# A change to a kernel

A Trainium2 kernel in Tile for eight cores. Each change is traced through the code before it is run; then its result is given, and at the end why.

## The inputs

From the reference program:

~~~python
kernel_name = 'mk_seq_preln_d1_jaxref_r8_8e1583'
~~~

The reference program's inputs, by name, type and shape, before any split over the cores:

~~~text
L0_attn_x: bfloat16 [16, 256, 128]
L0_attn_Wq: bfloat16 [128, 128]
L0_attn_bq: bfloat16 [128]
L0_attn_Wk: bfloat16 [128, 128]
L0_attn_bk: bfloat16 [128]
L0_attn_Wv: bfloat16 [128, 128]
L0_attn_bv: bfloat16 [128]
L0_attn_Wo: bfloat16 [128, 128]
L0_attn_bo: bfloat16 [128]
L0_ffn_Wg: bfloat16 [128, 8]
L0_ffn_Ws1: bfloat16 [128, 256]
L0_ffn_Ws3: bfloat16 [128, 256]
L0_ffn_Ws2: bfloat16 [256, 128]
L0_ffn_We1: bfloat16 [8, 128, 256]
L0_ffn_We3: bfloat16 [8, 128, 256]
L0_ffn_We2: bfloat16 [8, 256, 128]
~~~

## The kernel

This version passes the check below.

~~~python
import numpy as np
from concourse import mybir
BF = mybir.dt.bfloat16
HF = mybir.dt.float16
F32 = mybir.dt.float32
ACT = mybir.ActivationFunctionType
OP = mybir.AluOpType
ET = mybir.EngineType
H, DH, S, D, FF, E = 16, 8, 256, 128, 256, 8
SCALE = 1.0 / float(np.sqrt(DH))
def input_shard_spec():
    return {"L0_attn_x": (("core_a", "core_b", "hbm"), None, None)}
def _constants():
    p = np.arange(128)
    t = np.arange(2)
    pos = (2 * p[None, :] + t[:, None]).reshape(-1).astype(np.float32)
    inv = (1.0 / 10000.0 ** (np.arange(0, DH, 2, dtype=np.float32) / DH)).astype(np.float32)
    pair = (p % 8) // 2
    freq = np.where(pair % 2 == 0, inv[0], inv[2]).astype(np.float32)
    ang = freq[:, None] * pos[None, :]
    sign = np.where(p % 2 == 0, -1.0, 1.0).astype(np.float32)
    mask = np.zeros((128, 4), np.float32)
    mask[p, (p % 32) // 8] = 1.0
    return np.concatenate([np.eye(128, dtype=np.float32), mask, np.cos(ang), np.sin(ang) * sign[:, None]],
                          axis=1).astype(np.float16)
def kernel(tc, ins, outs):
    nc = tc.nc
    V, A, G, T, SP = nc.vector, nc.scalar, nc.gpsimd, nc.tensor, nc.sync
    x = ins["L0_attn_x"]
    out = outs[0]
    cb_d = nc.inline_tensor(_constants(), name="cb_tab")
    with tc.sbuf_pool(name="const", bufs=1) as cp, tc.sbuf_pool(name="work", bufs=2) as wp, \
            tc.psum_pool(name="pM", bufs=2) as pM, tc.psum_pool(name="pA", bufs=1) as pA, \
            tc.manual_schedule(engines={ET.PE, ET.Activation, ET.DVE, ET.Pool, ET.SP}):
        xs = cp.tile([128, 2, 2, 128], BF, name="xs")
        cb = cp.tile([128, 132], HF, name="cb")
        rope = cp.tile([128, 2, 256], HF, name="rope")
        W = {n: cp.tile([128, 128], BF, name="W" + n) for n in "qkvo"}
        brow = cp.tile([128, 4, 128], BF, name="brow")
        Wg = cp.tile([128, 8], BF, name="Wg")
        W1 = cp.tile([128, 9, 256], BF, name="W1")
        W3 = cp.tile([128, 9, 256], BF, name="W3")
        W2 = cp.tile([128, 9, 2, 128], BF, name="W2")
        def ldx(s):
            SP.dma_start(out=xs[:, s], in_=x[s, :, :].rearrange("(p t) d -> p t d", t=2))
        def ldw(n):
            SP.dma_start(out=W[n][:], in_=ins["L0_attn_W" + n][:, :])
        ldx(0)
        SP.dma_start(out=cb[:], in_=cb_d[:, 0:132])
        ldw("k")
        ldw("q")
        SP.dma_start(out=rope[:].rearrange("p a b -> p (a b)"), in_=cb_d[:, 132:644])
        ldw("v")
        ldx(1)
        ident = cb[:, 0:128]
        warm = cp.tile([128, 128], BF, name="warm")
        tiny = cp.tile([128, 4], F32, name="tiny")
        eps = cp.tile([128, 1], F32, name="eps")
        ones = cp.tile([128, 256], HF, name="ones")
        mhalf = cp.tile([128, 2], F32, name="mhalf")
        va = cp.tile([128, 2, 2, 16, 9], HF, name="va")
        mask = cp.tile([128, 4, 256], HF, name="mask")
        Wsw = {n: cp.tile([128, 128], BF, name="Wsw" + n) for n in "kq"}
        bsw = cp.tile([128, 2, 128], BF, name="bsw")
        V.memset(brow[:, 0:2], 0.0)
        V.memset(brow[:, 2:4], 0.0)
        for i, n in enumerate("kq"):
            G.dma_start(out=brow[0:1, i], in_=ins["L0_attn_b" + n][:].unsqueeze(0))
        SP.dma_start(out=brow[0:1, 2], in_=ins["L0_attn_bv"][:].unsqueeze(0))
        ldw("o")
        SP.dma_start(out=brow[0:1, 3], in_=ins["L0_attn_bo"][:].unsqueeze(0))
        SP.dma_start(out=Wg[:], in_=ins["L0_ffn_Wg"][:, :])
        SP.dma_start(out=W1[:, 8], in_=ins["L0_ffn_Ws1"][:, :])
        SP.dma_start(out=W3[:, 8], in_=ins["L0_ffn_Ws3"][:, :])
        SP.dma_start(out=W2[:, 8], in_=ins["L0_ffn_Ws2"][:, :].rearrange("(p c) d -> p c d", c=2))
        for h in range(2):
            es = slice(4 * h, 4 * h + 4)
            SP.dma_start(out=W1[:, es], in_=ins["L0_ffn_We1"][es].rearrange("e d f -> d e f"))
            SP.dma_start(out=W3[:, es], in_=ins["L0_ffn_We3"][es].rearrange("e d f -> d e f"))
            SP.dma_start(out=W2[:, es], in_=ins["L0_ffn_We2"][es].rearrange("e (p c) d -> p e c d", c=2))
        V.memset(warm[:], 0.0)
        V.memset(tiny[:], 1.0)
        V.memset(eps[:], 1e-5)
        V.memset(bsw[:], 0.0)
        V.memset(ones[:], 1.0)
        V.memset(mhalf[:], -0.5)
        V.memset(va[:, :, :, :, 8], 1.0)
        A.activation(tiny[:, 2:3], tiny[:, 0:1], ACT.Sqrt)
        def swap_w(n, eng):
            d2 = Wsw[n][:].rearrange("p (a b) -> p a b", b=2)
            s2 = W[n][:].rearrange("p (a b) -> p a b", b=2)
            for b in range(2):
                eng.tensor_copy(d2[:, :, b], s2[:, :, 1 - b])
        bd = bsw[0:1].rearrange("p i (a b) -> p i a b", b=2)
        bs = brow[0:1, 0:2].rearrange("p i (a b) -> p i a b", b=2)
        for b in range(2):
            G.tensor_copy(bd[:, :, :, b], bs[:, :, :, 1 - b])
        swap_w("k", G)
        G.tensor_copy(mask[:], cb[:, 128:132].unsqueeze(2).to_broadcast([128, 4, 256]))
        def pm(name="pm"):
            return pM.tile([128, 512], F32, name="pm")
        warm4 = warm[:].unsqueeze(1).to_broadcast([128, 4, 128])
        gt = [cp.tile([128, 2, 16], F32, name="gt%d" % s) for s in range(2)]
        rp = [cp.tile([128, 2, 8], F32, name="rp%d" % s) for s in range(2)]
        wps = pm()
        def warmup(n):
            for _ in range(n):
                T.matmul(wps[:], warm[:], warm4, start=True, stop=True)
        warmup(6)
        acc = [pA.tile([128, 512], F32, name="acc%d" % s) for s in range(2)]
        xn = [cp.tile([128, 2, 128], HF, name="xn%d" % s) for s in range(2)]
        xnT = [cp.tile([128, 256], HF, name="xnT%d" % s) for s in range(2)]
        rot = {n: [cp.tile([128, 256], HF, name="rot%s%d" % (n, s)) for s in range(2)] for n in "kq"}
        qm = cp.tile([128, 4, 256], HF, name="qm")
        qz = cp.tile([128, 16, 256], HF, name="qz")
        mv1 = [cp.tile([128, 2, 2], F32, name="mv1%d" % s) for s in range(2)]
        rs1 = [cp.tile([128, 2], F32, name="rs1%d" % s) for s in range(2)]
        def stats1(s):
            mv, rs = mv1[s], rs1[s]
            st = wp.tile([128, 2, 6], F32, name="st1")
            for t in range(2):
                V.bn_stats(st[:, t], xs[:, s, t])
            for t in range(2):
                V.bn_aggr(mv[:, t], st[:, t])
            if s == 0:
                sd = wp.tile([128, 2], F32, name="sd")
                A.activation(sd[:], mv[:, :, 1], ACT.Sqrt, bias=eps[:])
                A.activation(tiny[:, 3:4], tiny[:, 0:1], ACT.Exp)
                V.reciprocal(rs[:], sd[:])
            else:
                ve = wp.tile([128, 2], F32, name="ve")
                V.tensor_scalar(ve[:], mv[:, :, 1], 1e-5, None, OP.add)
                G.tensor_tensor(rs[:], ve[:], mhalf[:], OP.pow)
        def norm1(s):
            for t in range(2):
                V.tensor_scalar(xn[s][:, t], xs[:, s, t], mv1[s][:, t, 0:1], rs1[s][:, t:t + 1], OP.subtract, OP.mult)
        def trans(src, dst, eng=None):
            p = pm()
            pb = p[:].bitcast(HF)
            for t in range(2):
                T.transpose(pb[:, t * 128:(t + 1) * 128], src(t), ident)
            if eng is A:
                A.copy(dst[:], pb[:, 0:256])
            else:
                V.tensor_copy(dst[:], pb[:, 0:256])
        def xT(s):
            trans(lambda t: xn[s][:, t], xnT[s])
        pp = {}
        def proj_b(n, s):
            i = "kq".index(n)
            p = pp[n, s] = pm() if s else acc[1 - i]
            T.matmul(p[:, 0:256], brow[:, i], ones[:], start=True, stop=False, skip_group_check=True)
        def proj_s(n, s):
            T.matmul(pp[n, s][:, 256:512], bsw[:, "kq".index(n)], ones[:], start=False, stop=False,
                     skip_group_check=True)
        def proj_w(n, s):
            p = pp[n, s]
            T.matmul(p[:, 0:256], W[n][:], xnT[s][:], start=False, stop=True, skip_group_check=True)
            T.matmul(p[:, 256:512], Wsw[n][:], xnT[s][:], start=False, stop=True, skip_group_check=True)
        rr = {}
        kc = cp.tile([128, 512], HF, name="kc")
        def ropem(n, s, a, b):
            if (n, s) not in rr:
                rr[n, s] = wp.tile([128, 2, 256], HF, name="r")
            r = rr[n, s]
            pv_ = (kc if (n, s) == ("k", 0) else pp[n, s])[:].rearrange("p (h c) -> p h c", h=2)
            V.tensor_tensor(r[:, :, a:b], pv_[:, :, a:b], rope[:, :, a:b], OP.mult)
        def ropea(n, s, a, b):
            r = rr[n, s]
            V.tensor_tensor(rot[n][s][:, a:b], r[:, 0, a:b], r[:, 1, a:b], OP.add)
        def qmask(jp):
            V.tensor_tensor(qm[:, 2 * jp:2 * jp + 2],
                            rot["q"][0][:].unsqueeze(1).to_broadcast([128, 2, 256]),
                            mask[:, 2 * jp:2 * jp + 2], OP.mult)
        def qgroup(g):
            r = slice(32 * g, 32 * g + 32)
            V.tensor_tensor(qz[r, 4 * g:4 * g + 4], rot["q"][1][r].unsqueeze(1).to_broadcast([32, 4, 256]),
                            mask[r], OP.mult)
        def vproj(s, eng=None):
            p = pm()
            for t in range(2):
                o = p[:, t * 128:(t + 1) * 128]
                T.matmul(o, ones[:, 0:128], brow[:, 2], start=(t == 0), stop=False, skip_group_check=True)
                T.matmul(o, xnT[s][:, t * 128:(t + 1) * 128], W["v"][:], start=False, stop=True,
                         skip_group_check=True)
            (A.copy if eng is A else V.tensor_copy)(
                va[:, s, :, :, 0:8], p[:, 0:256].rearrange("p (t h e) -> p t h e", t=2, h=16))
        oT = [cp.tile([128, 256], HF, name="oT%d" % s) for s in range(2)]
        xn2T = [cp.tile([128, 256], HF, name="xn2T%d" % s) for s in range(2)]
        xw = [cp.tile([128, 9, 256], BF, name="xw%d" % s) for s in range(2)]
        o_ = [cp.tile([128, 2, 16, 8], HF, name="o%d" % s) for s in range(2)]
        xn2 = [cp.tile([128, 2, 128], HF, name="xn2%d" % s) for s in range(2)]
        w = [cp.tile([128, 2, 8], HF, name="w%d" % s) for s in range(2)]
        wT = [cp.tile([16, 128], HF, name="wT%d" % s) for s in range(2)]
        wd = [nc.dram_tensor("wd%d" % s, [16, 128], HF) for s in range(2)]
        wB = [cp.tile([128, 2, 8, 128], HF, name="wB%d" % s) for s in range(2)]
        outsb = cp.tile([128, 2, 2, 128], BF, name="outsb")
        every = [cp.tile([128, 8, n], BF, name="every%d" % i) for i, n in enumerate((256, 128, 128))]
        pv = [acc[s][:, 0:288].rearrange("p (t h e) -> p t h e", t=2, h=16) for s in range(2)]
        st2 = {}
        def resid(p, s, t, first, stop):
            T.matmul(p, ident, xs[:, s, t], start=first, stop=False, skip_group_check=True)
            T.matmul(p, ones[:, 0:128], brow[:, 3], start=False, stop=False, skip_group_check=True)
            T.matmul(p, oT[s][:, t * 128:(t + 1) * 128], W["o"][:], start=False, stop=stop, skip_group_check=True)
        def m_rec(s):
            rc = wp.tile([128, 2, 16], F32, name="rc")
            V.reciprocal(rc[:], pv[s][:, :, :, 8])
            st2["rc", s] = rc
        def m_norm(s):
            rc = st2["rc", s]
            V.tensor_tensor(o_[s][:], pv[s][:, :, :, 0:8], rc[:].unsqueeze(3).to_broadcast([128, 2, 16, 8]),
                            OP.mult)
        def m_oT(s, eng=None):
            trans(lambda t: o_[s][:, t].rearrange("p h e -> p (h e)"), oT[s], eng)
        y_ = {}
        def m_wo(s):
            y_[s] = pA.tile([128, 2, 128], F32, name="acc%d" % s)
            for t in range(2):
                resid(y_[s][:, t], s, t, t == 0, True)
        def m_stats(s):
            p = y_[s][:].rearrange("p t d -> p (t d)")
            mv = wp.tile([128, 2, 2], F32, name="mv2")
            st = wp.tile([128, 2, 6], F32, name="st2")
            for t in range(2):
                V.bn_stats(st[:, t], p[:, t * 128:(t + 1) * 128])
            for t in range(2):
                V.bn_aggr(mv[:, t], st[:, t])
            ve = wp.tile([128, 2], F32, name="ve")
            V.tensor_scalar(ve[:], mv[:, :, 1], 1e-5, None, OP.add)
            rs = wp.tile([128, 2], F32, name="rs2")
            G.tensor_tensor(rs[:], ve[:], mhalf[:], OP.pow)
            st2["mv", s] = (mv, rs)
        def m_xn2(s):
            p = y_[s][:].rearrange("p t d -> p (t d)")
            mv, rs = st2["mv", s]
            if s == 1:
                nm = wp.tile([128, 2], F32, name="nm")
                V.scalar_tensor_tensor(nm[:], mv[:, :, 0], -1.0, rs[:], OP.mult, OP.mult)
                for t in range(2):
                    A.activation(xn2[s][:, t], p[:, t * 128:(t + 1) * 128], ACT.Identity, bias=nm[:, t:t + 1],
                                 scale=rs[:, t:t + 1])
                return
            for t in range(2):
                V.tensor_scalar(xn2[s][:, t], p[:, t * 128:(t + 1) * 128], mv[:, t, 0:1], rs[:, t:t + 1],
                                OP.subtract, OP.mult)
        def m_x2T(s, eng=None):
            trans(lambda t: xn2[s][:, t], xn2T[s], eng)
            V.tensor_scalar(xw[s][:, 8], xn2T[s][:], 1.0 / 3.0, None, OP.mult)
        def m_gate(s):
            pg = pm()
            for t in range(2):
                T.matmul(pg[:, t * 8:(t + 1) * 8], xn2T[s][:, t * 128:(t + 1) * 128], Wg[:],
                         start=(t == 0), stop=True, skip_group_check=True)
            st2["g", s] = pg
        def m_top2(s):
            pg = st2["g", s]
            g8 = gt[s][:, :, 0:8]
            if s == 0:
                eg = wp.tile([128, 16], F32, name="eg")
                A.activation(eg[:], pg[:, 0:16], ACT.Exp, scale=-1.0)
                e1 = wp.tile([128, 16], F32, name="e1")
                V.tensor_scalar(e1[:], eg[:], 1.0, None, OP.add)
                V.reciprocal(g8, e1[:].rearrange("p (t e) -> p t e", t=2))
            else:
                z0 = wp.tile([128, 16], F32, name="z0")
                V.tensor_scalar(z0[:], pg[:, 0:16], 1e-20, None, OP.is_lt)
                z = wp.tile([128, 16], F32, name="eg")
                V.scalar_tensor_tensor(z[:], pg[:, 0:16], -1e-20, z0[:], OP.is_gt, OP.mult)
                x1 = wp.tile([128, 16], F32, name="e1")
                V.scalar_tensor_tensor(x1[:], z[:], 2e-20, pg[:, 0:16], OP.mult, OP.add)
                sg = wp.tile([128, 16], F32, name="sg")
                A.activation(sg[:], x1[:], ACT.Silu)
                rx = wp.tile([128, 16], F32, name="rx")
                V.reciprocal(rx[:], x1[:])
                V.tensor_tensor(g8, sg[:].rearrange("p (t e) -> p t e", t=2),
                                rx[:].rearrange("p (t e) -> p t e", t=2), OP.mult)
            m8 = wp.tile([128, 2, 8], F32, name="m8")
            for t in range(2):
                V.max(m8[:, t], gt[s][:, t, 0:8])
            V.tensor_copy(rp[s][:, :, 0:2], m8[:, :, 0:2])
            den = wp.tile([128, 2], F32, name="den")
            V.tensor_tensor(den[:], m8[:, :, 0], m8[:, :, 1], OP.add)
            rep = wp.tile([128, 2, 16], F32, name="rep")
            for t in range(2):
                V.match_replace(rep[:, t], rp[s][:, t], gt[s][:, t], 0.0)
            d3 = wp.tile([128, 2], F32, name="d3")
            V.tensor_scalar(d3[:], den[:], 3.0, None, OP.mult)
            df = wp.tile([128, 2, 8], F32, name="df")
            V.tensor_tensor(df[:], g8, rep[:, :, 0:8], OP.subtract)
            rd = wp.tile([128, 2], F32, name="rd")
            V.reciprocal(rd[:], d3[:])
            V.tensor_tensor(w[s][:], df[:], rd[:].unsqueeze(2).to_broadcast([128, 2, 8]), OP.mult)
        def m_wT(s):
            p = pm()
            pb = p[:].bitcast(HF)
            T.transpose(pb[0:16, 0:128], w[s][:].rearrange("p t e -> p (t e)"), ident)
            A.copy(wT[s][:], pb[0:16, 0:128])
            SP.dma_start(out=wd[s][:, :], in_=wT[s][:])
            SP.dma_start(out=wB[s][:].rearrange("p t e n -> p (t e n)"),
                         in_=wd[s][:, :].flatten().unsqueeze(0).to_broadcast([128, 2048]))
        def x_pool(s, e0, e1, eng):
            for t in range(2):
                eng.tensor_tensor(xw[s][:, e0:e1, t * 128:(t + 1) * 128], wB[s][:, t, e0:e1],
                                  xn2T[s][:, t * 128:(t + 1) * 128].unsqueeze(1).to_broadcast([128, e1 - e0, 128]),
                                  OP.mult)
        def m_xw(s, ep):
            pw = pM.tile([128, 2, 256], F32, name="pm")
            for ei in range(2):
                for t in range(2):
                    e = 2 * ep + ei
                    T.matmul(pw[:, ei, t * 128:(t + 1) * 128], w[s][:, t, e:e + 1].to_broadcast([128, 128]),
                             ident, start=True, stop=True, skip_group_check=True)
            V.tensor_tensor(xw[s][:, 2 * ep:2 * ep + 2], pw[:],
                            xn2T[s][:].unsqueeze(1).to_broadcast([128, 2, 256]), OP.mult)
        stats1(0)
        norm1(0)
        proj_b("k", 0)
        proj_b("q", 0)
        xT(0)
        swap_w("q", V)
        stats1(1)
        G.memset(qz[:], 0.0)
        for s in range(2):
            for i in range(8):
                G.memset(gt[s][:, :, 8 + i:9 + i], -1.0 - i)
                if i < 6:
                    G.memset(rp[s][:, :, 2 + i:3 + i], -1.0 - i)
        proj_s("k", 0)
        proj_s("q", 0)
        warmup(1)
        proj_w("k", 0)
        proj_w("q", 0)
        A.copy(kc[:], pp["k", 0][:])
        ropem("q", 0, 0, 256)
        ropem("k", 0, 0, 128)
        ropea("q", 0, 0, 256)
        ropea("k", 0, 0, 128)
        qmask(0)
        ropem("k", 0, 128, 256)
        ropea("k", 0, 128, 256)
        qmask(1)
        norm1(1)
        vproj(0, A)
        warmup(5)
        units = [(0, kt, [(4 * g + 2 * jp + j) for g in (2 * gp, 2 * gp + 1) for j in range(2)])
                 for jp in range(2) for kt in range(2) for gp in range(2)]
        units += [(1, kt, list(range(4 * g, 4 * g + 4))) for g in range(4) for kt in range(2)]
        with tc.psum_pool(name="pS", bufs=2) as pS:
            ps_ = {}
            pe_ = {}
            def score(i):
                s, kt, hs = units[i]
                ps = pS.tile([128, 4, 256], F32, name="ps")
                ks = slice(kt * 128, (kt + 1) * 128)
                for a in range(2):
                    h = hs[2 * a]
                    if s == 0:
                        r = slice(32 * (h // 4), 32 * (h // 4) + 32)
                        T.matmul(ps[:, 2 * a:2 * a + 2], rot["k"][0][r, ks], qm[r, h % 4:h % 4 + 2],
                                 start=True, stop=True, tile_position=(r.start, 0))
                    else:
                        T.matmul(ps[:, 2 * a:2 * a + 2], rot["k"][1][:, ks], qz[:, h:h + 2], start=True, stop=True)
                ps_[i] = ps
            def expo(i):
                pe = wp.tile([128, 4, 256], BF, name="pe", bufs=3)
                A.activation(pe[:], ps_[i][:], ACT.Exp, scale=SCALE)
                pe_[i] = pe
            def pvmm(i):
                s, kt, hs = units[i]
                for a, h in enumerate(hs):
                    for qt in range(2):
                        T.matmul(pv[s][:, qt, h], pe_[i][:, a, qt * 128:(qt + 1) * 128],
                                 va[:, s, kt, h], start=(i % 8 == 0 and a + qt == 0),
                                 stop=(kt == 1), skip_group_check=True)
            def filler(i, n=3):
                s = units[i][0]
                for _ in range(n):
                    T.matmul(acc[s][:, 288:512].rearrange("p (a b) -> p a b", b=112), warm[:],
                             warm[:, 0:112].unsqueeze(1).to_broadcast([128, 2, 112]),
                             start=False, stop=True, skip_group_check=True)
            def F(i, n=2):
                return lambda: filler(i, n)
            pre = {0: [lambda: warmup(2)], 1: [lambda: warmup(2)]}
            extra = {
                0: [lambda: xT(1)],
                1: [lambda: proj_b("k", 1), lambda: proj_s("k", 1), lambda: proj_w("k", 1),
                    lambda: ropem("k", 1, 0, 256), lambda: ropea("k", 1, 0, 256)],
                2: [lambda: proj_b("q", 1), lambda: proj_s("q", 1), lambda: proj_w("q", 1),
                    lambda: ropem("q", 1, 0, 256), lambda: ropea("q", 1, 0, 256), lambda: qgroup(0)],
                3: [lambda: vproj(1), lambda: qgroup(1)],
                4: [F(3), lambda: qgroup(2)],
                5: [F(4), lambda: qgroup(3)],
                6: [F(5)],
                7: [F(6)],
                8: [lambda: m_rec(0), lambda: m_norm(0), lambda: m_oT(0)],
                9: [lambda: m_wo(0), lambda: m_stats(0)],
                11: [lambda: m_xn2(0)],
                12: [lambda: m_x2T(0)],
                13: [lambda: m_gate(0)],
                14: [lambda: m_top2(0)],
                15: [lambda: m_wT(0), lambda: m_xw(0, 0)],
            }
            score(0)
            score(1)
            for i in range(16):
                expo(i)
                for f in pre.get(i, ()):
                    f()
                if i + 2 < 16:
                    score(i + 2)
                if i > 0:
                    pvmm(i - 1)
                for f in extra.get(i, ()):
                    f()
            pvmm(15)
        A.activation(tiny[:, 2:3], tiny[:, 0:1], ACT.Silu)
        order = [(0, 0, 256, (e,)) for e in (8, 0, 1, 2, 3, 4, 5, 6, 7)]
        order += [(1, 0, 256, (8,))]
        for t in range(2):
            order += [(1, t * 128, 128, es) for es in ((0, 1), (2, 3), (4, 5), (6, 7))]
        NU = len(order)
        h1_, h3_, h_ = {}, {}, {}
        with tc.psum_pool(name="pH", bufs=2) as pH:
            def fill(i, Wt, src, name):
                s, n0, nt, es = order[i]
                p = pH.tile([128, 512], F32, name=name)
                v = p[:, 0:len(es) * 2 * nt].rearrange("p (e c n) -> p e c n", e=len(es), c=2)
                for ei, e in enumerate(es):
                    for c in range(2):
                        T.matmul(v[:, ei, c], Wt[:, e].rearrange("p (m c) -> p c m", c=2)[:, c],
                                 src(s, e)[:, n0:n0 + nt], start=True, stop=True, skip_group_check=True)
                return p
            def fill1(i):
                h1_[i] = fill(i, W1, lambda s, e: xn2T[s], "h1")
            def fill3(i):
                h3_[i] = fill(i, W3, lambda s, e: xw[s][:, e], "h3")
            def act(i):
                s, n0, nt, es = order[i]
                n = len(es) * 2 * nt
                sl = wp.tile([128, 512], BF, name="sl", bufs=3)
                A.activation(sl[:, 0:n], h1_[i][:, 0:n], ACT.Silu)
                h = wp.tile([128, 512], BF, name="h", bufs=3)
                V.tensor_tensor(h[:, 0:n], h3_[i][:, 0:n], sl[:, 0:n], OP.mult)
                h_[i] = h[:, 0:n].rearrange("p (e c n) -> p e c n", e=len(es), c=2)
            def ymm(i):
                s, n0, nt, es = order[i]
                for t in range(nt // 128):
                    tt = n0 // 128 + t
                    for ei, e in enumerate(es):
                        for c in range(2):
                            T.matmul(y_[s][:, tt], h_[i][:, ei, c, t * 128:(t + 1) * 128], W2[:, e, c],
                                     start=False, stop=(e == 7 and c == 1), skip_group_check=True)
            def send(k):
                s, t0, nt = ((0, 0, 2), (1, 0, 1), (1, 1, 1))[k]
                V.tensor_copy(outsb[:, s, t0:t0 + nt], y_[s][:, t0:t0 + nt])
                with tc.collective(replica_groups=[list(range(8))], shared_outs=[every[k][:]], sems=1) as cc:
                    (recv,) = cc.sems
                    inc = cc.remote_dma_broadcast_einops(
                        every[k][:], outsb[:, s, t0:t0 + nt].rearrange("p t d -> p (t d)"), remote_sem=recv,
                        repeat="R p f -> S p R f")
                    cc.wait_inc(recv, inc, acquire=[every[k][:]])
                o = out[:, :, :].rearrange("(r s) (p t) d -> s p r t d", s=2, t=2)[s]
                SP.dma_start(out=o[:, :, t0:t0 + nt], in_=every[k][:].rearrange("p r (t d) -> p r t d", t=nt))
            extra2 = {
                0: [lambda: m_oT(1, A)],
                1: [lambda: m_xw(0, 1), lambda: m_wo(1), lambda: m_stats(1)],
                3: [lambda: x_pool(0, 4, 6, G), lambda: m_xn2(1)],
                4: [lambda: m_x2T(1, A), lambda: x_pool(0, 6, 8, G)],
                5: [lambda: m_gate(1), lambda: m_top2(1)],
                7: [lambda: m_xw(1, 0)],
                8: [lambda: m_xw(1, 1)],
                9: [lambda: m_xw(1, 2), lambda: send(0)],
                10: [lambda: m_xw(1, 3)],
                14: [lambda: send(1)],
            }
            m_rec(1)
            m_norm(1)
            fill1(0)
            fill3(0)
            for i in range(NU):
                act(i)
                if i + 1 < NU:
                    fill1(i + 1)
                    fill3(i + 1)
                if i > 0:
                    ymm(i - 1)
                for f in extra2.get(i, ()):
                    f()
            ymm(NU - 1)
            send(2)
~~~

## The check

Each version is built for the chip and then run in the instruction-level simulator with its race detector on. The run must end, and the outputs must be finite and agree with the reference within bounds. A version can fail by a data race, a semaphore race, a deadlock, NaN or inf, wrong values, a read of memory that it has not written, or a refusal by the build. The simulator fills memory that was never written with NaN and refuses most reads of bytes that still belong to an earlier tile. Tile gives a tile its slot at its first write; tiles of one tag take their slots in the order in which the code first writes them, while other ready work may be reordered; a deadlock over slots is found when the kernel is built.

## Change 1, to the kernel above

~~~diff
--- before.py
+++ after.py
@@ -111,8 +111,8 @@
         xn = [cp.tile([128, 2, 128], HF, name="xn%d" % s) for s in range(2)]
         xnT = [cp.tile([128, 256], HF, name="xnT%d" % s) for s in range(2)]
         rot = {n: [cp.tile([128, 256], HF, name="rot%s%d" % (n, s)) for s in range(2)] for n in "kq"}
-        qm = cp.tile([128, 4, 256], HF, name="qm")
-        qz = cp.tile([128, 16, 256], HF, name="qz")
+        qz = [cp.tile([128, 16, 256], HF, name="qz%d" % s) for s in range(2)]
+        V.memset(qz[0][:, 0:4], 0.0)
         mv1 = [cp.tile([128, 2, 2], F32, name="mv1%d" % s) for s in range(2)]
         rs1 = [cp.tile([128, 2], F32, name="rs1%d" % s) for s in range(2)]
         def stats1(s):
@@ -146,42 +146,61 @@
         def xT(s):
             trans(lambda t: xn[s][:, t], xnT[s])
         pp = {}
-        def proj_b(n, s):
+        def proj_b(n):
             i = "kq".index(n)
-            p = pp[n, s] = pm() if s else acc[1 - i]
+            p = pp[n, 0] = acc[1 - i]
             T.matmul(p[:, 0:256], brow[:, i], ones[:], start=True, stop=False, skip_group_check=True)
-        def proj_s(n, s):
-            T.matmul(pp[n, s][:, 256:512], bsw[:, "kq".index(n)], ones[:], start=False, stop=False,
+        def proj_s(n):
+            T.matmul(pp[n, 0][:, 256:512], bsw[:, "kq".index(n)], ones[:], start=False, stop=False,
                      skip_group_check=True)
         def proj_w(n, s):
+            if s:
+                pp[n, s] = pm()
             p = pp[n, s]
-            T.matmul(p[:, 0:256], W[n][:], xnT[s][:], start=False, stop=True, skip_group_check=True)
+            T.matmul(p[:, 0:256], W[n][:], xnT[s][:], start=bool(s), stop=True, skip_group_check=True)
             T.matmul(p[:, 256:512], Wsw[n][:], xnT[s][:], start=False, stop=True, skip_group_check=True)
+        bcol = cp.tile([128, 4], F32, name="bcol")
+        bvc = cp.tile([128, 1], BF, name="bvc")
+        bo2 = cp.tile([128, 128], HF, name="bo2")
+        G.memset(bo2[:], 0.0)
+        def bias_cols():
+            p = pm()
+            rows = [brow[:, 0], bsw[:, 0], brow[:, 1], bsw[:, 1], brow[:, 2]]
+            for j, r in enumerate(rows):
+                T.matmul(p[:, j:j + 1], r, ones[:, 0:1], start=(j == 0), stop=True, skip_group_check=True)
+            V.tensor_copy(bcol[:], p[:, 0:4])
+            V.tensor_copy(bvc[:], p[:, 4:5])
+        def bias_out():
+            p = pm()
+            T.matmul(p[0:1, 0:128], bvc[:], W["o"][:], start=True, stop=False, skip_group_check=True)
+            T.matmul(p[0:1, 0:128], ones[:, 0:1], brow[:, 3], start=False, stop=True, skip_group_check=True)
+            V.tensor_copy(bo2[0:1], p[0:1, 0:128])
         rr = {}
         kc = cp.tile([128, 512], HF, name="kc")
         def ropem(n, s, a, b):
             if (n, s) not in rr:
                 rr[n, s] = wp.tile([128, 2, 256], HF, name="r")
             r = rr[n, s]
-            pv_ = (kc if (n, s) == ("k", 0) else pp[n, s])[:].rearrange("p (h c) -> p h c", h=2)
+            if s:
+                for h in range(2):
+                    V.scalar_tensor_tensor(r[:, h, a:b], pp[n, s][:, 256 * h + a:256 * h + b],
+                                           bcol[:, 2 * "kq".index(n) + h:2 * "kq".index(n) + h + 1],
+                                           rope[:, h, a:b], OP.add, OP.mult)
+                return
+            pv_ = (kc if n == "k" else pp[n, s])[:].rearrange("p (h c) -> p h c", h=2)
             V.tensor_tensor(r[:, :, a:b], pv_[:, :, a:b], rope[:, :, a:b], OP.mult)
         def ropea(n, s, a, b):
             r = rr[n, s]
             V.tensor_tensor(rot[n][s][:, a:b], r[:, 0, a:b], r[:, 1, a:b], OP.add)
-        def qmask(jp):
-            V.tensor_tensor(qm[:, 2 * jp:2 * jp + 2],
-                            rot["q"][0][:].unsqueeze(1).to_broadcast([128, 2, 256]),
-                            mask[:, 2 * jp:2 * jp + 2], OP.mult)
-        def qgroup(g):
+        def qgroup(s, g, a=0, n=4, eng=None):
             r = slice(32 * g, 32 * g + 32)
-            V.tensor_tensor(qz[r, 4 * g:4 * g + 4], rot["q"][1][r].unsqueeze(1).to_broadcast([32, 4, 256]),
-                            mask[r], OP.mult)
+            (eng or V).tensor_tensor(qz[s][r, 4 * g + a:4 * g + a + n],
+                                     rot["q"][s][r].unsqueeze(1).to_broadcast([32, n, 256]), mask[r, a:a + n], OP.mult)
         def vproj(s, eng=None):
             p = pm()
             for t in range(2):
                 o = p[:, t * 128:(t + 1) * 128]
-                T.matmul(o, ones[:, 0:128], brow[:, 2], start=(t == 0), stop=False, skip_group_check=True)
-                T.matmul(o, xnT[s][:, t * 128:(t + 1) * 128], W["v"][:], start=False, stop=True,
+                T.matmul(o, xnT[s][:, t * 128:(t + 1) * 128], W["v"][:], start=(t == 0), stop=True,
                          skip_group_check=True)
             (A.copy if eng is A else V.tensor_copy)(
                 va[:, s, :, :, 0:8], p[:, 0:256].rearrange("p (t h e) -> p t h e", t=2, h=16))
@@ -200,7 +219,7 @@
         st2 = {}
         def resid(p, s, t, first, stop):
             T.matmul(p, ident, xs[:, s, t], start=first, stop=False, skip_group_check=True)
-            T.matmul(p, ones[:, 0:128], brow[:, 3], start=False, stop=False, skip_group_check=True)
+            T.matmul(p, ones[:, 0:128], bo2[:], start=False, stop=False, skip_group_check=True)
             T.matmul(p, oT[s][:, t * 128:(t + 1) * 128], W["o"][:], start=False, stop=stop, skip_group_check=True)
         def m_rec(s):
             rc = wp.tile([128, 2, 16], F32, name="rc")
@@ -253,6 +272,10 @@
                          start=(t == 0), stop=True, skip_group_check=True)
             st2["g", s] = pg
         def m_top2(s):
+            m_top2a(s)
+            m_top2b(s)
+            m_top2c(s)
+        def m_top2a(s):
             pg = st2["g", s]
             g8 = gt[s][:, :, 0:8]
             if s == 0:
@@ -270,6 +293,11 @@
                 V.scalar_tensor_tensor(x1[:], z[:], 2e-20, pg[:, 0:16], OP.mult, OP.add)
                 sg = wp.tile([128, 16], F32, name="sg")
                 A.activation(sg[:], x1[:], ACT.Silu)
+                st2["x", s] = (sg, x1)
+        def m_top2b(s):
+            g8 = gt[s][:, :, 0:8]
+            if s == 1:
+                sg, x1 = st2["x", s]
                 rx = wp.tile([128, 16], F32, name="rx")
                 V.reciprocal(rx[:], x1[:])
                 V.tensor_tensor(g8, sg[:].rearrange("p (t e) -> p t e", t=2),
@@ -277,6 +305,10 @@
             m8 = wp.tile([128, 2, 8], F32, name="m8")
             for t in range(2):
                 V.max(m8[:, t], gt[s][:, t, 0:8])
+            st2["m", s] = m8
+        def m_top2c(s):
+            g8 = gt[s][:, :, 0:8]
+            m8 = st2["m", s]
             V.tensor_copy(rp[s][:, :, 0:2], m8[:, :, 0:2])
             den = wp.tile([128, 2], F32, name="den")
             V.tensor_tensor(den[:], m8[:, :, 0], m8[:, :, 1], OP.add)
@@ -294,7 +326,7 @@
             p = pm()
             pb = p[:].bitcast(HF)
             T.transpose(pb[0:16, 0:128], w[s][:].rearrange("p t e -> p (t e)"), ident)
-            A.copy(wT[s][:], pb[0:16, 0:128])
+            V.tensor_copy(wT[s][:], pb[0:16, 0:128])
             SP.dma_start(out=wd[s][:, :], in_=wT[s][:])
             SP.dma_start(out=wB[s][:].rearrange("p t e n -> p (t e n)"),
                          in_=wd[s][:, :].flatten().unsqueeze(0).to_broadcast([128, 2048]))
@@ -314,19 +346,22 @@
                             xn2T[s][:].unsqueeze(1).to_broadcast([128, 2, 256]), OP.mult)
         stats1(0)
         norm1(0)
-        proj_b("k", 0)
-        proj_b("q", 0)
+        proj_b("k")
+        proj_b("q")
         xT(0)
         swap_w("q", V)
         stats1(1)
-        G.memset(qz[:], 0.0)
+        for g in range(1, 4):
+            G.memset(qz[0][:, 4 * g:4 * g + 4], 0.0)
+        for g in range(4):
+            G.memset(qz[1][:, 4 * g:4 * g + 4], 0.0)
         for s in range(2):
             for i in range(8):
                 G.memset(gt[s][:, :, 8 + i:9 + i], -1.0 - i)
                 if i < 6:
                     G.memset(rp[s][:, :, 2 + i:3 + i], -1.0 - i)
-        proj_s("k", 0)
-        proj_s("q", 0)
+        proj_s("k")
+        proj_s("q")
         warmup(1)
         proj_w("k", 0)
         proj_w("q", 0)
@@ -335,16 +370,15 @@
         ropem("k", 0, 0, 128)
         ropea("q", 0, 0, 256)
         ropea("k", 0, 0, 128)
-        qmask(0)
+        qgroup(0, 0, 0, 2)
+        qgroup(0, 0, 2, 2)
         ropem("k", 0, 128, 256)
         ropea("k", 0, 128, 256)
-        qmask(1)
+        qgroup(0, 1)
         norm1(1)
         vproj(0, A)
         warmup(5)
-        units = [(0, kt, [(4 * g + 2 * jp + j) for g in (2 * gp, 2 * gp + 1) for j in range(2)])
-                 for jp in range(2) for kt in range(2) for gp in range(2)]
-        units += [(1, kt, list(range(4 * g, 4 * g + 4))) for g in range(4) for kt in range(2)]
+        units = [(s, kt, list(range(4 * g, 4 * g + 4))) for s in range(2) for g in range(4) for kt in range(2)]
         with tc.psum_pool(name="pS", bufs=2) as pS:
             ps_ = {}
             pe_ = {}
@@ -354,16 +388,13 @@
                 ks = slice(kt * 128, (kt + 1) * 128)
                 for a in range(2):
                     h = hs[2 * a]
-                    if s == 0:
-                        r = slice(32 * (h // 4), 32 * (h // 4) + 32)
-                        T.matmul(ps[:, 2 * a:2 * a + 2], rot["k"][0][r, ks], qm[r, h % 4:h % 4 + 2],
-                                 start=True, stop=True, tile_position=(r.start, 0))
-                    else:
-                        T.matmul(ps[:, 2 * a:2 * a + 2], rot["k"][1][:, ks], qz[:, h:h + 2], start=True, stop=True)
+                    T.matmul(ps[:, 2 * a:2 * a + 2], rot["k"][s][:, ks], qz[s][:, h:h + 2], start=True, stop=True)
                 ps_[i] = ps
             def expo(i):
                 pe = wp.tile([128, 4, 256], BF, name="pe", bufs=3)
-                A.activation(pe[:], ps_[i][:], ACT.Exp, scale=SCALE)
+                for a in (0, 2) if i == 0 else (0,):
+                    b = a + 2 if i == 0 else 4
+                    A.activation(pe[:, a:b], ps_[i][:, a:b], ACT.Exp, scale=SCALE)
                 pe_[i] = pe
             def pvmm(i):
                 s, kt, hs = units[i]
@@ -372,33 +403,22 @@
                         T.matmul(pv[s][:, qt, h], pe_[i][:, a, qt * 128:(qt + 1) * 128],
                                  va[:, s, kt, h], start=(i % 8 == 0 and a + qt == 0),
                                  stop=(kt == 1), skip_group_check=True)
-            def filler(i, n=3):
-                s = units[i][0]
-                for _ in range(n):
-                    T.matmul(acc[s][:, 288:512].rearrange("p (a b) -> p a b", b=112), warm[:],
-                             warm[:, 0:112].unsqueeze(1).to_broadcast([128, 2, 112]),
-                             start=False, stop=True, skip_group_check=True)
-            def F(i, n=2):
-                return lambda: filler(i, n)
-            pre = {0: [lambda: warmup(2)], 1: [lambda: warmup(2)]}
+            pre = {0: [lambda: warmup(1)], 1: [lambda: warmup(1)]}
             extra = {
-                0: [lambda: xT(1)],
-                1: [lambda: proj_b("k", 1), lambda: proj_s("k", 1), lambda: proj_w("k", 1),
-                    lambda: ropem("k", 1, 0, 256), lambda: ropea("k", 1, 0, 256)],
-                2: [lambda: proj_b("q", 1), lambda: proj_s("q", 1), lambda: proj_w("q", 1),
-                    lambda: ropem("q", 1, 0, 256), lambda: ropea("q", 1, 0, 256), lambda: qgroup(0)],
-                3: [lambda: vproj(1), lambda: qgroup(1)],
-                4: [F(3), lambda: qgroup(2)],
-                5: [F(4), lambda: qgroup(3)],
-                6: [F(5)],
-                7: [F(6)],
-                8: [lambda: m_rec(0), lambda: m_norm(0), lambda: m_oT(0)],
-                9: [lambda: m_wo(0), lambda: m_stats(0)],
+                0: [lambda: xT(1), bias_cols],
+                1: [lambda: proj_w("k", 1), lambda: qgroup(0, 2), lambda: ropem("k", 1, 0, 256),
+                    lambda: ropea("k", 1, 0, 256)],
+                2: [lambda: proj_w("q", 1), lambda: ropem("q", 1, 0, 256), lambda: qgroup(0, 3),
+                    lambda: ropea("q", 1, 0, 256)],
+                3: [lambda: vproj(1), lambda: qgroup(1, 0), lambda: qgroup(1, 2, eng=G)],
+                4: [bias_out, lambda: qgroup(1, 1)],
+                8: [lambda: m_rec(0), lambda: m_norm(0)],
+                9: [lambda: m_oT(0), lambda: qgroup(1, 3)],
+                10: [lambda: m_wo(0), lambda: m_stats(0)],
                 11: [lambda: m_xn2(0)],
                 12: [lambda: m_x2T(0)],
                 13: [lambda: m_gate(0)],
                 14: [lambda: m_top2(0)],
-                15: [lambda: m_wT(0), lambda: m_xw(0, 0)],
             }
             score(0)
             score(1)
@@ -440,7 +460,11 @@
                 sl = wp.tile([128, 512], BF, name="sl", bufs=3)
                 A.activation(sl[:, 0:n], h1_[i][:, 0:n], ACT.Silu)
                 h = wp.tile([128, 512], BF, name="h", bufs=3)
-                V.tensor_tensor(h[:, 0:n], h3_[i][:, 0:n], sl[:, 0:n], OP.mult)
+                src = h3_[i]
+                if i in (3, 5, 7, 10, 12, 14):
+                    src = wp.tile([128, 512], BF, name="h3c")
+                    A.copy(src[:, 0:n], h3_[i][:, 0:n])
+                V.tensor_tensor(h[:, 0:n], src[:, 0:n], sl[:, 0:n], OP.mult)
                 h_[i] = h[:, 0:n].rearrange("p (e c n) -> p e c n", e=len(es), c=2)
             def ymm(i):
                 s, n0, nt, es = order[i]
@@ -452,7 +476,7 @@
                                      start=False, stop=(e == 7 and c == 1), skip_group_check=True)
             def send(k):
                 s, t0, nt = ((0, 0, 2), (1, 0, 1), (1, 1, 1))[k]
-                V.tensor_copy(outsb[:, s, t0:t0 + nt], y_[s][:, t0:t0 + nt])
+                A.copy(outsb[:, s, t0:t0 + nt], y_[s][:, t0:t0 + nt])
                 with tc.collective(replica_groups=[list(range(8))], shared_outs=[every[k][:]], sems=1) as cc:
                     (recv,) = cc.sems
                     inc = cc.remote_dma_broadcast_einops(
@@ -461,30 +485,42 @@
                     cc.wait_inc(recv, inc, acquire=[every[k][:]])
                 o = out[:, :, :].rearrange("(r s) (p t) d -> s p r t d", s=2, t=2)[s]
                 SP.dma_start(out=o[:, :, t0:t0 + nt], in_=every[k][:].rearrange("p r (t d) -> p r t d", t=nt))
-            extra2 = {
-                0: [lambda: m_oT(1, A)],
-                1: [lambda: m_xw(0, 1), lambda: m_wo(1), lambda: m_stats(1)],
-                3: [lambda: x_pool(0, 4, 6, G), lambda: m_xn2(1)],
-                4: [lambda: m_x2T(1, A), lambda: x_pool(0, 6, 8, G)],
-                5: [lambda: m_gate(1), lambda: m_top2(1)],
+            ha = {
+                2: [lambda: m_xn2(1)],
+                5: [lambda: m_top2b(1)],
+                6: [lambda: m_top2c(1)],
+            }
+            hb = {
+                0: [lambda: m_xw(0, 1), lambda: m_stats(1), lambda: m_wT(0)],
+                3: [lambda: m_x2T(1, A)],
+                4: [lambda: m_gate(1), lambda: m_top2a(1)],
+                1: [lambda: x_pool(0, 4, 6, G), lambda: x_pool(0, 6, 8, G)],
                 7: [lambda: m_xw(1, 0)],
                 8: [lambda: m_xw(1, 1)],
                 9: [lambda: m_xw(1, 2), lambda: send(0)],
                 10: [lambda: m_xw(1, 3)],
                 14: [lambda: send(1)],
             }
+            fill1(0)
+            fill3(0)
+            fill1(1)
             m_rec(1)
             m_norm(1)
-            fill1(0)
-            fill3(0)
+            m_xw(0, 0)
+            m_oT(1, A)
+            fill3(1)
+            m_wo(1)
             for i in range(NU):
                 act(i)
-                if i + 1 < NU:
-                    fill1(i + 1)
-                    fill3(i + 1)
+                for f in ha.get(i, ()):
+                    f()
                 if i > 0:
                     ymm(i - 1)
-                for f in extra2.get(i, ()):
+                if i + 2 < NU:
+                    fill1(i + 2)
+                for f in hb.get(i, ()):
                     f()
+                if i + 2 < NU:
+                    fill3(i + 2)
             ymm(NU - 1)
             send(2)
~~~

### Trace

1. Hunks in order.
 - `qm` goes. `qz` becomes two tiles [128,16,256] fp16, and a V memset covers heads 0:4 of `qz[0]`.
 - `proj_b`/`proj_s` serve shard 0 only (`acc` banks). `proj_w(n,1)` takes its own `pm` tile with `start=bool(s)`. New tiles are `bcol`, `bvc` and `bo2`; `bias_cols` and `bias_out` take `pm` tiles.
 - `ropem` for s=1 adds the bias column. `qgroup(s,g,a,n,eng)` replaces `qmask`. `vproj` loses its bias matmul, and `resid` uses `bo2`.
 - `m_top2` splits into a, b and c, carrying `st2["x",s]` and `st2["m",s]`. `m_wT` copies on V.
 - `qz` memsets are per group; `units` runs s, g, kt; `score` contracts 128 partitions; `expo(0)` is in halves; `filler` goes; `extra` is rearranged.
 - `act` copies h3 through `h3c` for six units. `send` copies on A. The FFN loop prefetches two units, with `ha` and `hb`.

2. Masked queries. `qgroup` writes `qz[s][r, 4g+a:4g+a+n]` from `mask[r, a:a+n]`; both operands are [32,n,256] on rows 32g..32g+31. Mask column j is one on rows 32g+8j..+7, which is head 4g+j. Is the rest of each column zero? `V.memset(qz[0][:, 0:4], 0.0)` and the G memsets for g=1..3 and for all four groups of `qz[1]` cover every partition, and all precede the first `qgroup`. The full contraction therefore equals the old 32-row one.

3. Are the groups written before the scores? score(0..3) needs g=0,1, written before the loop. score(4) comes at i=2, after `qgroup(0,2)` in extra 1. score(6) at i=4 follows extra 2. score(8) at i=6 follows `qgroup(1,0)` in extra 3. score(10) at i=8 follows extra 4, score(12) at i=10 follows the G write in extra 3, and score(14) at i=12 follows extra 9. G touches only SBUF there.

4. PV sums. Unit 8s opens with `start=(i % 8 == 0 and a + qt == 0)`, clearing the bits of the `acc[s]` bank. Each later head's kt=0 matmul finds clear bits and overwrites, and kt=1 adds, matching the Trainium skill's PSUM page on `first_mm` and its bank-wide zero region. Before that, `acc[0]` held the q projection, read by `ropem("q",0,...)` ahead of pvmm(0). `filler` wrote only columns 288:512, which nobody reads.

5. Shard 0 projections: `proj_b` starts the bank, `proj_s` overwrites 256:512 on clear bits, and `proj_w` adds with start False. Shard 1: start True on 0:256, then overwrite on 256:512. No bias is in PSUM there; does it return? `bias_cols` writes columns 0..3 as k, swapped k, q, swapped q, each the column sum of a tile whose only nonzero row is 0. `ropem` picks `2 * "kq".index(n) + h` and computes (psum + bias) * rope, with one PSUM tensor input and an fp32 [128,1] scalar. `bias_cols` is in extra 0 and its first reader in extra 1.

6. Value bias. Dropping bv from `va` leaves the normalised output short by exactly bv, because column 8 is the sum of the same weights. `bias_out` forms bvc^T Wo + bo on partition 0: start True, then an add. `bo2` is zeroed by G, then row 0 is written by V; `ones^T bo2` spreads that row to all tokens. Extra 4 precedes `m_wo(0)` in extra 10. The bf16 `bvc` adds no rounding of bv, which is a bfloat16 input like the weights.
 `vproj` with t=0 starting the bank and t=1 overwriting clear columns is sound.

7. Slots of `pm` (two). `wps` lives until `pre[1]`. In its shadow one slot serves xT(0), vproj(0), xT(1) and bias_cols, each fully read by A or V in code before the next first write. Could proj_w("k",1) wait for a reader behind itself? The last `warmup` and both bias copies come earlier in code, so no. Later, proj_w q, vproj(1), bias_out, m_oT(0), m_x2T(0) and m_gate(0) each have readers at once or one trip later; `pg` of s=1 is read entirely within `m_top2a`, before `m_xw(1,0)`.
 Tag `r` runs q0, k0, k1, q1: k1's write in extra 1 follows the last q0 read, and q1's follows `ropea("k",0,128,256)`.

8. FFN prefetch, 18 units, `h1` and `h3` with two slots each. Before the loop: units 0 and 1. At trip i, act(i) reads both tiles, then fill1(i+2) and fill3(i+2) take those slots. Trip 0 fills 2, trip 8 fills 10, trip 15 fills 17.
 pH is 4 banks, after pS has closed; pM and pA hold the other 4.

9. Data for fill3. Unit 1 (expert 0) follows `m_xw(0,0)`. Unit 3 (expert 2), filled in trip 1, follows `m_xw(0,1)` in hb[0]. Unit 5 (expert 4), trip 3, follows `x_pool` in hb[1], itself after `m_wT(0)` in hb[0]. Unit 9, trip 7, follows `m_x2T(1)` in hb[3]. Unit 10, trip 8, follows `m_xw(1,0)` in hb[7], whose `w[1]` comes from `m_top2c(1)` in ha[6]. Units 11, 12, 13 in trips 9, 10, 11 follow hb[8], hb[9], hb[10].

10. Accumulators. `m_wo(1)` takes the acc1 slot after `m_rec(1)` and `m_norm(1)` have read it. m_stats(1) in hb[0] and m_xn2(1) in ha[2] read it before ymm(9) in trip 10. send(0) in trip 9 follows ymm(8); send(1) in trip 14 follows ymm(13), the last of t=0. A copy reading y_[1] while PE goes on to t=1 shares a bank; that is one tile, so Tile orders the pair.

11. The split of `m_top2`: for s=0, a writes g8 and b takes the max; for s=1, b fetches `(sg, x1)`. The order ha[5], ha[6] follows hb[4]. `h3c` has two slots and is consumed at once by V; its bf16 rounding precedes an already bf16 product. ScalarE may read PSUM, so the copies in `act` and `send` are legal.

12. Space: `qz` adds 8 KiB and `qm` frees 2 KiB; the big tiles total roughly 75 KiB, far below the limit.

13. Nothing found fails. The riskiest new access is `fill3(5)` reading `xw[0][:, 4]` after the DRAM round trip of `m_wT(0)`; `hb[1]`'s `x_pool(0, 4, 6, G)` precedes it and the DMA lines are unaltered. Next is the bias rerouting, closed by the `bcol` index and by `bo2`. The expectation is a pass, with residual risk in numeric bounds and unprinted builder checks.

Verdict before the run: it passes the check (chance of passing: 84 in 100).

### Result

The version passed the check.

## Why change 1 passed

A near version read memory that it had not written, or went out of bounds:

~~~text
concourse.bass_interp.WorkerFailure: Worker process crashed during simulation: 1 (exit code 1), 2 (exit code 1), 3 (exit code 1), 4 (exit code 1), 5 (exit code 1), 6 (exit code 1), 7 (exit code 1), 8 (exit code 1)
Worker 1 raised RuntimeError: Attempt to read data for sbuf tensor xw0_204 (id: 54) accessed memory that's uninitialized
(The other workers' errors are in this exception's `raised`, and on stderr.)
~~~

From that version to this one:

~~~diff
--- before.py
+++ after.py
@@ -494,5 +494,6 @@
                 0: [lambda: m_xw(0, 1), lambda: m_stats(1), lambda: m_wT(0)],
                 3: [lambda: m_x2T(1, A)],
-                4: [lambda: m_gate(1), lambda: m_top2a(1), lambda: x_pool(0, 4, 6, G), lambda: x_pool(0, 6, 8, G)],
+                4: [lambda: m_gate(1), lambda: m_top2a(1)],
+                1: [lambda: x_pool(0, 4, 6, G), lambda: x_pool(0, 6, 8, G)],
                 7: [lambda: m_xw(1, 0)],
                 8: [lambda: m_xw(1, 1)],
~~~

The risky place is the lookahead. `order[5]` is shard 0, expert 4, and the new loop calls `fill3(i + 2)`, so `fill3(5)` runs at the end of trip 3 and reads `xw[0][:, 4]`. Only `x_pool(0, 4, 6, G)` writes that slice. In this version it stands in `hb[1]`, two trips earlier, and after `m_wT(0)` in `hb[0]`, which starts the copies that fill `wB[0]`. Tile then orders the Pool write before the matmul read.

The near version put both `x_pool` calls in `hb[4]`. Trip 3 came first, so `fill3(5)` met bytes that nothing had written; Tile cannot make a read wait for a write that the code issues later. The message names `xw0_204`, the tile `xw[0]`, as uninitialized. It names neither slice nor instruction; expert 4 is the likely one, because `fill3(6)` in trip 4 comes after `hb[4]` and is covered.

In the kernel before the change, the lookahead was one unit: `fill3(5)` ran in trip 4, after `x_pool(0, 4, 6, G)` in `extra2[3]`.

The deciding rule, that memory is written before it is read, comes from the message and the stated check; the trip numbers come from the code.

On a chip. No chip run of this version is shown, and a pass in the simulator leaves that open.

The trace in hindsight. The forecast was right. Step 9 decided it: it set "Unit 5 (expert 4), trip 3" against `x_pool` in `hb[1]`, and step 13 named that read as the riskiest new access. The recount agrees: 18 units, `fill3(5)` in trip 3, `hb` run before `fill3` within a trip. The pass settles the doubts left over numeric bounds and unprinted builder checks for this simulator run, including the bias moved through `bcol` and `bo2`. Step 12's total was an estimate.

To carry over. When a software pipeline's lookahead grows from one unit to two, recompute for each unit the trip in which its fill now runs, and check that the helper writing its operand is issued in an earlier trip, or earlier in that same trip.
